# A change to a kernel

A Trainium2 kernel in raw Bass. Each change is traced through the code before it is run; then its result is given, and at the end why.

## The inputs

From the reference program:

~~~python
kernel_name = 'mk_dlrm_tower_d1_rec_r8_c2f529'
~~~

The reference program's inputs, by name, type and shape:

~~~text
dense_ctx: float32 [512, 16]
ids: int32 [512, 39]
tbl_0: float32 [12500, 32]
tbl_1: float32 [12500, 32]
tbl_2: float32 [12500, 32]
tbl_3: float32 [1000, 32]
tbl_4: float32 [1250, 32]
tbl_5: float32 [1000, 32]
tbl_6: float32 [125000, 32]
tbl_7: float32 [1000, 32]
tbl_8: float32 [12500, 32]
tbl_9: float32 [12500, 32]
tbl_10: float32 [125000, 32]
tbl_11: float32 [1000, 32]
tbl_12: float32 [125000, 32]
tbl_13: float32 [12500, 32]
tbl_14: float32 [125000, 32]
tbl_15: float32 [12500, 32]
tbl_16: float32 [12500, 32]
tbl_17: float32 [125000, 32]
tbl_18: float32 [1250, 32]
tbl_19: float32 [1250, 32]
tbl_20: float32 [12500, 32]
tbl_21: float32 [125000, 32]
tbl_22: float32 [1000, 32]
tbl_23: float32 [1000, 32]
tbl_24: float32 [1250, 32]
tbl_25: float32 [1250, 32]
tbl_26: float32 [12500, 32]
tbl_27: float32 [1250, 32]
tbl_28: float32 [1000, 32]
tbl_29: float32 [1250, 32]
tbl_30: float32 [1250, 32]
tbl_31: float32 [1000, 32]
tbl_32: float32 [12500, 32]
tbl_33: float32 [12500, 32]
tbl_34: float32 [12500, 32]
tbl_35: float32 [1000, 32]
tbl_36: float32 [1250, 32]
tbl_37: float32 [1000, 32]
tbl_38: float32 [12500, 32]
W_top1: float32 [416, 512]
b_top1: float32 [512]
W_top2: float32 [512, 256]
b_top2: float32 [256]
W_top3: float32 [256, 1]
L0_rec_W0: float32 [1521, 200]
L0_rec_W1: float32 [3900, 200]
L0_rec_W2: float32 [3900, 200]
L0_rec_b0: float32 [200]
L0_rec_b1: float32 [200]
L0_rec_b2: float32 [200]
~~~

## The kernel

This version passes the check below.

~~~python
from contextlib import ExitStack
import concourse.bass as bass
from concourse import mybir
F32 = mybir.dt.float32
F32R = mybir.dt.float32r
I32 = mybir.dt.int32
U32 = mybir.dt.uint32
ALU = mybir.AluOpType
ACT = mybir.ActivationFunctionType
AX = mybir.AxisListType
BATCH, FIELDS, DIM = 512, 39, 32
HIDDEN, MIX = 100, 200
CONTEXT, TOP1, TOP2 = 16, 512, 256
TOP1_ROWS = HIDDEN + CONTEXT // 4
P = 128
GROUPS, FIELD_TILES = 5, 8
LANES, HIDDEN_TILES = 25, 4
ROWS = GROUPS * LANES
CHUNK_BATCH = 8
CHUNK = CHUNK_BATCH * DIM
CHUNKS = BATCH // CHUNK_BATCH
BLOCKS = CHUNK // P
GATHERS = 3
GATHER = FIELDS * CHUNK_BATCH // GATHERS
assert GATHER * GATHERS == FIELDS * CHUNK_BATCH and GATHER <= P
UNIT = 4
UNITS_OF_LAYER = [FIELD_TILES // UNIT, FIELD_TILES * HIDDEN_TILES // UNIT, FIELD_TILES * HIDDEN_TILES // UNIT]
UNITS_PER_STEP = sum(UNITS_OF_LAYER)
PASSES_PER_STEP = 3
WHOLE = {1: 3}
SPLIT_PER_STEP = UNITS_PER_STEP - len(WHOLE)
SLOTS = 3
ADD, TURN, ACTIVATE = SLOTS, 3, SLOTS + 3
DIRECT_HALVES = [(1,), (1,), (0, 1)]
SUM_BATCH = 4
FINISHED = ACTIVATE + 2 * CHUNK_BATCH // SUM_BATCH
def sums_at(p, distance):
    parts = [(half, b) for half in DIRECT_HALVES[p.layer] for b in range(0, CHUNK_BATCH, SUM_BATCH)]
    k = distance - ACTIVATE - (p.layer < 2)
    return parts[k:k + 1] if k >= 0 else []
LAYER0_AFTER = 5
STEP = [(1, 0, 0, LAYER0_AFTER), (0, 1, 0, UNITS_OF_LAYER[0]), (1, 0, LAYER0_AFTER, UNITS_OF_LAYER[1]),
        (2, -1, 0, UNITS_OF_LAYER[2])]
OPENING = [(0, 0), (0, 1), (1, 0)]
CLOSING = [(1, CHUNKS - 1), (2, CHUNKS - 2), (2, CHUNKS - 1)]
def whole_passes(passes):
    return [(layer, chunk, n) for layer, chunk in passes for n in range(UNITS_OF_LAYER[layer])]
SCHEDULE = whole_passes(OPENING) + [(layer, step + ahead, n) for step in range(1, CHUNKS - 1)
                                    for layer, ahead, first, end in STEP for n in range(first, end)]
SCHEDULE += whole_passes(CLOSING)
POSITION = {unit: k for k, unit in enumerate(SCHEDULE)}
IS_WHOLE = [WHOLE.get(layer) == n for layer, _, n in SCHEDULE]
ORDER = [(layer, chunk) for layer, chunk, n in SCHEDULE if n == UNITS_OF_LAYER[layer] - 1]
NUMBER = {p: n for n, p in enumerate(ORDER)}
LOOP_FIRST = 3
def bank_of(layer, chunk):
    return {(0, 1): 3, (1, 0): 2, (2, CHUNKS - 1): 3}.get((layer, chunk), layer)
class Pass:
    def __init__(self, layer, chunk, like=None):
        self.layer, self.chunk = layer, chunk
        self.fixed = isinstance(chunk, int)
        self.like = chunk if self.fixed else like
        self.units = UNITS_OF_LAYER[layer]
        self.bank = bank_of(layer, chunk) if self.fixed else layer
    def number(self, back=0):
        if self.fixed:
            return NUMBER[self.layer, self.chunk - back]
        return self.chunk * PASSES_PER_STEP + (NUMBER[self.layer, self.like - back] - self.like * PASSES_PER_STEP)
    def before_in_banks(self):
        if not self.fixed:
            return self.number(back=1) + 1
        start = POSITION[self.layer, self.chunk, 0]
        before = [n + 1 for n, p in enumerate(ORDER) if bank_of(*p) == self.bank and POSITION[(*p, 0)] < start]
        return before[-1] if before else None
    def unit(self, n=0):
        first = POSITION[self.layer, self.like, n]
        return first if self.fixed else self.chunk * UNITS_PER_STEP + (first - self.like * UNITS_PER_STEP)
    def all_units(self):
        return self.unit(self.units - 1) + 1
    def whole(self, n):
        return WHOLE.get(self.layer) == n
    def split(self, n, fixed=False):
        first = IS_WHOLE[:POSITION[self.layer, self.like, n]].count(False)
        return first if self.fixed or fixed else self.chunk * SPLIT_PER_STEP + (first - self.like * SPLIT_PER_STEP)
    def slot(self, n):
        return self.split(n, fixed=True) % SLOTS
    def before_in_slot(self, n):
        unit = POSITION[self.layer, self.like, n]
        same = [u for u in range(unit) if IS_WHOLE[u] == self.whole(n)]
        places = 1 if self.whole(n) else SLOTS
        return None if len(same) < places else self.unit(n) + (same[-places] + 1 - unit)
class Run:
    def __init__(self, p, first, end):
        self.p, self.first, self.end = p, first, end
    def ends_pass(self):
        return self.p is not None and self.end == self.p.units
def all_of(layer, chunk):
    return Run(Pass(layer, chunk), 0, UNITS_OF_LAYER[layer])
def step_runs(c, like):
    passes = {layer: Pass(layer, c + ahead, like + ahead) for layer, ahead, _, _ in STEP}
    return [Run(passes[layer], first, end) for layer, _, first, end in STEP]
class Segment:
    def __init__(self, runs, behind=(), ahead=None, fresh=False, pieces=None):
        self.runs, self.behind, self.ahead = runs, list(behind), ahead
        self.fresh, self.pieces = fresh, pieces or {}
    def timeline(self):
        ends, at = {}, -sum(r.end - r.first for r in self.behind)
        for r in self.behind + self.runs:
            at += r.end - r.first
            if r.ends_pass():
                ends[at - 1] = r.p
        units = [(r.p, n) for r in self.runs for n in range(r.first, r.end)]
        following = units[1:] + [(self.ahead, 0) if self.ahead else (None, 0)]
        steps = [(p, n, q, m) for (p, n), (q, m) in zip(units, following)]
        if not self.ahead:
            steps += [(None, 0, None, 0)] * FINISHED
        for k, (p, n, q, m) in enumerate(steps):
            yield p, n, q, m, {k - e: done for e, done in ends.items() if k > e}, self.pieces.get(k, ())
def run_segments(engine, run):
    first, second, third = [all_of(*p) for p in OPENING]
    opening = [first, Run(None, 0, ACTIVATE - 1), second, third]
    run(Segment(opening, (), Pass(1, 1), fresh=True, pieces=PIECES_AFTER))
    run(Segment(step_runs(1, 1), opening, Pass(1, 2)))
    run(Segment(step_runs(2, 2), step_runs(1, 1), Pass(1, 3)))
    with engine.Fori(LOOP_FIRST, CHUNKS - 1 - (SLOTS - 1), SLOTS) as c:
        for s in range(SLOTS):
            like = LOOP_FIRST + s
            run(Segment(step_runs(c + s, like), step_runs(c + s - 1, like - 1), Pass(1, c + s + 1, like + 1)))
    run(Segment([all_of(*p) for p in CLOSING], step_runs(CHUNKS - 2, CHUNKS - 2)))
def pair_runs():
    runs = []
    for g in range(GROUPS):
        for lane in range(3 * FIELD_TILES):
            field = FIELD_TILES * ((g + lane // FIELD_TILES) % GROUPS) + lane % FIELD_TILES
            p = g * LANES + lane
            if runs and runs[-1][0] + runs[-1][2] == p and runs[-1][1] + runs[-1][2] == field:
                runs[-1][2] += 1
            else:
                runs.append([p, field, 1])
    return runs
PAIR_RUNS = pair_runs()
PIECES = [(layer, n) for layer in range(3) for n in range(UNITS_OF_LAYER[layer]) if WHOLE.get(layer) != n]
RAWS = 3
PIECES_BEFORE = range(0, 5)
PIECES_AFTER = {1: range(5, 9), 4: range(9, 11), 5: range(11, 13), 7: range(13, 14), 8: range(14, 15),
                9: range(15, 16), 10: range(16, len(PIECES))}
def split_places(layer, n):
    first = UNIT * (n - (n > WHOLE.get(layer, n)))
    return slice(first, first + UNIT)
def tower(nc, table, context_t, ids, table_start, identity, w0, w0_mirror, w1, w2, biases,
          w_top1, b_top1, w_top2, b_top2, w_top3, out):
    with ExitStack() as whole:
        def sb(stack, name, shape, dt=F32):
            return stack.enter_context(nc.sbuf_tensor(name, shape, dt))
        def sem(name):
            return whole.enter_context(nc.semaphore(name))
        x_rows = nc.dram_tensor("x_rows", (CHUNKS, GROUPS * FIELD_TILES, CHUNK), F32, kind="Internal").ap()
        hidden_rows = [nc.dram_tensor(f"hidden_rows{n}", (HIDDEN, CHUNK), F32, kind="Internal").ap() for n in range(2)]
        w = [sb(whole, f"w{layer}_split", [P, (UNITS_OF_LAYER[layer] - (layer in WHOLE)) * UNIT, 2, MIX], F32R)
             for layer in range(3)]
        w_whole = sb(whole, "w_whole", [P, len(WHOLE), UNIT, MIX])
        mixed = sb(whole, "mixed", [P, 4, BATCH])
        bias = sb(whole, "bias", [P, 3, 2])
        top1_bias = sb(whole, "top1_bias", [P, TOP1 // P])
        top2_bias = sb(whole, "top2_bias", [P, TOP2 // P])
        ident = sb(whole, "ident", [P, P])
        all_ids = sb(whole, "all_ids", [P, CHUNKS, GATHERS], I32)
        first_rows = sb(whole, "first_rows", [P, GATHERS], I32)
        rows_now = sb(whole, "rows_now", [P, GATHERS], I32)
        gathered = sb(whole, "gathered", [P, GATHERS, DIM])
        with ExitStack() as main:
            fields = [None] * SLOTS
            fields[1] = sb(main, "fields1", [P, FIELD_TILES, CHUNK])
            hidden1 = sb(main, "hidden1", [P, HIDDEN_TILES, CHUNK])
            fields[0] = sb(main, "fields0", [P, FIELD_TILES, CHUNK])
            pair = sb(main, "pair", [P, CHUNK])
            z = [sb(main, f"z{n}", [P, UNIT, CHUNK]) for n in range(SLOTS)]
            z_hi = [sb(main, f"z_hi{n}", [P, UNIT, CHUNK], F32R) for n in range(SLOTS)]
            z_lo = [sb(main, f"z_lo{n}", [P, UNIT, CHUNK], F32R) for n in range(SLOTS)]
            z_whole = sb(main, "z_whole", [P, UNIT, CHUNK])
            cross = sb(main, "cross", [P, BLOCKS, MIX])
            total = sb(main, "total", [P, BLOCKS, MIX])
            hidden_out = [sb(main, f"hidden_out{n}", [P, CHUNK]) for n in range(2)]
            hidden2 = [sb(main, "hidden2_0", [P, HIDDEN_TILES, CHUNK])]
            with ExitStack() as opening:
                raw = [sb(opening, f"raw{n}", [P, UNIT, MIX]) for n in range(RAWS)]
            mirror = [z[n + 1][:, :, 0:MIX] for n in range(UNITS_OF_LAYER[0])]
            fields[2] = sb(main, "fields2", [P, FIELD_TILES, CHUNK])
            hidden2 += [sb(main, f"hidden2_{n}", [P, HIDDEN_TILES, CHUNK]) for n in (1, 2)]
        closing = whole.enter_context(ExitStack())
        top1 = sb(closing, "top1", [P, 4, TOP1])
        top2 = sb(closing, "top2", [P, TOP1 // P, TOP2])
        top3 = sb(closing, "top3", [P, TOP2 // P])
        t1 = sb(closing, "t1", [P, TOP1 // P, BATCH])
        t2 = sb(closing, "t2", [P, TOP2 // P, BATCH])
        y_row = sb(closing, "y_row", [P, BATCH])
        mix = [whole.enter_context(nc.psum_tensor(f"mix{n}", [P, BLOCKS, 2 * CHUNK], F32)) for n in range(4)]
        raw_loaded = [sem(f"raw_loaded{n}") for n in range(RAWS)]
        mirror_loaded = sem("mirror_loaded")
        w0_folded = sem("w0_folded")
        whole_loaded = sem("whole_loaded")
        w_hi_made = sem("w_hi_made")
        w_lo_made = sem("w_lo_made")
        small_loaded = sem("small_loaded")
        ids_loaded = sem("ids_loaded")
        padding_zero = sem("padding_zero")
        padding_stored = sem("padding_stored")
        rows_made = sem("rows_made")
        rows_gathered = sem("rows_gathered")
        rows_stored = sem("rows_stored")
        fields_loaded = sem("fields_loaded")
        pair_loaded = sem("pair_loaded")
        products_made = sem("products_made")
        hi_made = sem("hi_made")
        lo_made = sem("lo_made")
        units_mixed = sem("units_mixed")
        cross_copied = sem("cross_copied")
        totals_made = sem("totals_made")
        passes_turned = sem("passes_turned")
        passes_summed = sem("passes_summed")
        hidden_activated = [sem(f"hidden_activated{n}") for n in range(2)]
        hidden_stored = [sem(f"hidden_stored{n}") for n in range(2)]
        hidden_loaded = [sem(f"hidden_loaded{n}") for n in range(2)]
        top1_loaded, top23_loaded = sem("top1_loaded"), sem("top23_loaded")
        t1_mixed, t1_made = sem("t1_mixed"), sem("t1_made")
        t2_mixed, t2_made = sem("t2_mixed"), sem("t2_made")
        y_mixed, y_made, y_stored = sem("y_mixed"), sem("y_made"), sem("y_stored")
        waits_passed = {"sp": sem("sp_waits_passed"), "pool": sem("pool_waits_passed")}
        block = whole.enter_context(nc.Block())
        def wait_alone(engine, name, semaphore, count):
            engine.wait_ge(semaphore, count)
            engine.sem_inc(waits_passed[name], 1)
        def hidden_of(p):
            if p.layer == 1:
                return hidden2[p.like % SLOTS]
            return hidden2[2] if p.fixed and p.chunk == 0 else hidden1
        def turned(p):
            return mix[p.bank][0:HIDDEN, :, 0:CHUNK]
        def t1_bank(m):
            return mix[m // 2][:, m % 2]
        @block.sync
        def _(sp):
            def load_fields(c, like):
                wait_alone(sp, "sp", rows_stored, c * 16 + 16)
                rows = x_rows[bass.ds(c, 1), :, :].rearrange("c (g i) s -> (c g) (i s)", i=FIELD_TILES)
                sp.dma_start(fields[like % SLOTS][0:ROWS].rearrange("p i s -> p (i s)"),
                             rows.unsqueeze(1).to_broadcast([GROUPS, LANES, FIELD_TILES * CHUNK])
                             ).then_inc(fields_loaded, 16)
                for p, f, n in PAIR_RUNS:
                    sp.dma_start(pair[p:p + n, :],
                                 x_rows[bass.ds(c, 1), f:f + n, :].rearrange("c f s -> (c f) s")
                                 ).then_inc(pair_loaded, 16)
            def move_hidden(p, last_user):
                wait_alone(sp, "sp", hidden_activated[p.layer], p.chunk + 1)
                if last_user:
                    wait_alone(sp, "sp", products_made, last_user.all_units())
                if not p.fixed or p.chunk > 0:
                    wait_alone(sp, "sp", hidden_loaded[p.layer], p.chunk * 16)
                sp.dma_start(hidden_rows[p.layer], hidden_out[p.layer][0:HIDDEN, :]).then_inc(hidden_stored[p.layer], 16)
                wait_alone(sp, "sp", hidden_stored[p.layer], p.chunk * 16 + 16)
                rows = hidden_rows[p.layer].rearrange("(l j) s -> l (j s)", j=HIDDEN_TILES)
                sp.dma_start(hidden_of(p)[0:ROWS].rearrange("p j s -> p (j s)"),
                             rows.unsqueeze(0).to_broadcast([GROUPS, LANES, HIDDEN_TILES * CHUNK])
                             ).then_inc(hidden_loaded[p.layer], 16)
            def load_raw(n):
                layer, unit = PIECES[n]
                if n >= RAWS:
                    sp.wait_ge(w_lo_made, n + 1 - RAWS)
                sp.dma_start(raw[n % RAWS][0:ROWS], (w0, w1, w2)[layer][:, unit]).then_inc(raw_loaded[n % RAWS], 16)
            for n in range(UNITS_OF_LAYER[0]):
                load_raw(n)
                sp.dma_start(mirror[n][0:ROWS], w0_mirror[:, n]).then_inc(mirror_loaded, 16)
            load_raw(2)
            for k, layer in enumerate(WHOLE):
                sp.dma_start(w_whole[0:ROWS, k], (w0, w1, w2)[layer][:, WHOLE[layer]]).then_inc(whole_loaded, 16)
            sp.wait_ge(padding_zero, 1)
            sp.dma_start(x_rows[:, FIELDS, :], pair[0:CHUNKS, :]).then_inc(padding_stored, 16)
            for tile, source in [(bias[0:HIDDEN], biases), (top1_bias[:], b_top1), (top2_bias[:], b_top2),
                                 (ident[:], identity), (mixed[HIDDEN:TOP1_ROWS], context_t)]:
                sp.dma_start(tile, source).then_inc(small_loaded, 16)
            for n in range(UNITS_OF_LAYER[0] + 1, 5):
                load_raw(n)
            sp.wait_ge(padding_stored, 16)
            load_fields(0, 0)
            for n in range(5, 9):
                load_raw(n)
            sp.wait_ge(products_made, UNITS_OF_LAYER[0])
            load_fields(1, 1)
            for n in range(9, 14):
                load_raw(n)
            def run(segment):
                step = segment.runs[0].p
                if step.layer == 1 and segment.ahead:
                    last_user = Pass(0, 1) if step.fixed and step.chunk == 1 else Pass(2, step.chunk - 2, step.like - 2)
                    wait_alone(sp, "sp", products_made, last_user.all_units())
                    load_fields(step.chunk + 1, step.like + 1)
                ended = [r.p for r in segment.behind[-1:] + segment.runs[:-1] if r.ends_pass()]
                for p in ended:
                    if p.layer < 2:
                        move_hidden(p, step if p.layer == 0 and step.layer == 1 else None)
                    if p.fixed and (p.layer, p.chunk) == (0, 0):
                        for n in range(14, len(PIECES)):
                            load_raw(n)
                if segment.pieces:
                    sp.wait_ge(w_lo_made, len(PIECES))
                if not segment.ahead:
                    sp.wait_ge(products_made, step.all_units())
                    sp.dma_start(top1[0:TOP1_ROWS], w_top1).then_inc(top1_loaded, 16)
            run_segments(sp, run)
            sp.wait_ge(y_made, 1)
            sp.dma_start(out, y_row[0:1, :]).then_inc(y_stored, 16)
            sp.wait_ge(y_stored, 16)
        @block.gpsimd
        def _(pool):
            pool.wait_ge(ids_loaded, 32)
            with pool.Fori(0, CHUNKS) as c:
                pool.tensor_tensor(rows_now[0:GATHER, :],
                                   all_ids[0:GATHER, bass.ds(c, 1), :].rearrange("p c q -> p (c q)"),
                                   first_rows[0:GATHER, :], ALU.add).then_inc(rows_made, 1)
                wait_alone(pool, "pool", rows_made, c + 1)
                for q in range(GATHERS):
                    pool.indirect_dma_start(
                        out=gathered[0:GATHER, q, :], out_offset=None, in_=table,
                        in_offset=bass.IndirectOffsetOnAxis(ap=rows_now[0:GATHER, q:q + 1].bitcast(U32), axis=0),
                    ).then_inc(rows_gathered, 16)
                wait_alone(pool, "pool", rows_gathered, c * (16 * GATHERS) + 16 * GATHERS)
                pool.dma_start(x_rows[bass.ds(c, 1), 0:FIELDS, :].rearrange("c f (b d) -> (c f b) d", d=DIM)
                               .rearrange("(q p) d -> p q d", p=GATHER),
                               gathered[0:GATHER]).then_inc(rows_stored, 16)
                wait_alone(pool, "pool", rows_stored, c * 16 + 16)
        @block.scalar
        def _(act):
            act.dma_start(all_ids[0:GATHER], ids).then_inc(ids_loaded, 16)
            act.dma_start(first_rows[0:GATHER], table_start).then_inc(ids_loaded, 16)
            def split_weights(pieces):
                for n in pieces:
                    layer, unit = PIECES[n]
                    if layer == 0:
                        act.wait_ge(w0_folded, n + 1)
                    else:
                        act.wait_ge(raw_loaded[n % RAWS], 16 * (n // RAWS) + 16)
                    act.activation(w[layer][0:ROWS, split_places(layer, unit), 0, :], raw[n % RAWS][0:ROWS], ACT.Copy
                                   ).then_inc(w_hi_made, 1)
            def make_hi(p, n):
                act.wait_ge(products_made, p.unit(n) + 1)
                if p.before_in_slot(n) is not None:
                    act.wait_ge(units_mixed, p.before_in_slot(n))
                act.activation(z_hi[p.slot(n)][0:ROWS], z[p.slot(n)][0:ROWS], ACT.Copy).then_inc(hi_made, 1)
            def copy_cross(p):
                act.wait_ge(units_mixed, p.all_units())
                act.activation(cross[:], mix[p.bank][:, :, MIX:2 * MIX], ACT.Copy).then_inc(cross_copied, 1)
            def activate(p):
                act.wait_ge(passes_turned, p.number() + 1)
                if p.layer < 2:
                    if not p.fixed or p.chunk > 0:
                        act.wait_ge(hidden_stored[p.layer], p.chunk * 16)
                    act.activation(hidden_out[p.layer][0:HIDDEN, :], turned(p)[:, 0], ACT.Relu,
                                   bias=bias[0:HIDDEN, p.layer, 0:1]).then_inc(hidden_activated[p.layer], 1)
            def sum_direct(p, half, first):
                row = 2 + half if p.layer == 2 else p.layer
                for b in range(first, first + SUM_BATCH):
                    columns = turned(p)[:, half, DIM * b:DIM * (b + 1)]
                    last = act.activation(columns, columns, ACT.Relu, bias=bias[0:HIDDEN, p.layer, half:half + 1],
                                          accum_out=mixed[0:HIDDEN, row, bass.ds(p.chunk * CHUNK_BATCH + b, 1)])
                if (half, first + SUM_BATCH) == (1, CHUNK_BATCH):
                    last.then_inc(passes_summed, 1)
            def run(segment):
                for p, n, _, _, ended, pieces in segment.timeline():
                    if ACTIVATE in ended:
                        activate(ended[ACTIVATE])
                    if ADD in ended:
                        copy_cross(ended[ADD])
                    if p and not p.whole(n):
                        make_hi(p, n)
                    for distance in sorted(ended, reverse=True):
                        for half, first in sums_at(ended[distance], distance):
                            sum_direct(ended[distance], half, first)
                    split_weights(pieces)
            split_weights(PIECES_BEFORE)
            act.wait_ge(small_loaded, 16 * 5)
            run_segments(act, run)
            act.wait_ge(products_made, CHUNKS * UNITS_PER_STEP)
            act.dma_start(top2[:], w_top2.rearrange("(k p) n -> p k n", p=P)).then_inc(top23_loaded, 16)
            act.dma_start(top3[:], w_top3).then_inc(top23_loaded, 16)
            for m in range(TOP1 // P):
                act.wait_ge(t1_mixed, m + 1)
                act.activation(t1[:, m], t1_bank(m), ACT.Relu, bias=top1_bias[:, m:m + 1]).then_inc(t1_made, 1)
            for m in range(TOP2 // P):
                act.wait_ge(t2_mixed, m + 1)
                act.activation(t2[:, m], mix[2][:, m], ACT.Relu, bias=top2_bias[:, m:m + 1]).then_inc(t2_made, 1)
            act.wait_ge(y_mixed, 1)
            act.activation(y_row[0:1, :], mix[3][0:1, 0, :], ACT.Copy).then_inc(y_made, 1)
        @block.vector
        def _(dve):
            dve.memset(pair[:], 0.0).then_inc(padding_zero, 1)
            for n in range(UNITS_OF_LAYER[0]):
                dve.wait_ge(raw_loaded[n], 16)
                dve.wait_ge(mirror_loaded, 16 * UNITS_OF_LAYER[0])
                dve.tensor_tensor(raw[n][0:ROWS], raw[n][0:ROWS], mirror[n][0:ROWS], ALU.add).then_inc(w0_folded, 1)
            def split_weights(pieces):
                for n in pieces:
                    layer, unit = PIECES[n]
                    split = w[layer][0:ROWS, split_places(layer, unit)]
                    dve.wait_ge(w_hi_made, n + 1)
                    dve.tensor_tensor(split[:, :, 1, :], raw[n % RAWS][0:ROWS], split[:, :, 0, :].bitcast(F32),
                                      ALU.subtract).then_inc(w_lo_made, 1)
            def make_products(p, n):
                j, i = divmod(n * UNIT, FIELD_TILES)
                if p.layer == 0:
                    if n == 0:
                        dve.wait_ge(pair_loaded, p.chunk * (16 * len(PAIR_RUNS)) + 16 * len(PAIR_RUNS))
                        dve.wait_ge(fields_loaded, p.chunk * 16 + 16)
                    other = pair[0:ROWS, :]
                else:
                    if n == 0:
                        dve.wait_ge(hidden_loaded[p.layer - 1], p.chunk * 16 + 16)
                    other = hidden_of(Pass(p.layer - 1, p.chunk, p.like))[0:ROWS, j, :]
                if p.whole(n):
                    if p.before_in_slot(n) is not None:
                        dve.wait_ge(units_mixed, p.before_in_slot(n))
                elif not p.fixed or p.split(n) >= SLOTS:
                    dve.wait_ge(lo_made, p.split(n) + 1 - SLOTS)
                place = z_whole if p.whole(n) else z[p.slot(n)]
                dve.tensor_tensor(place[0:ROWS], fields[p.like % SLOTS][0:ROWS, i:i + UNIT, :],
                                  other.unsqueeze(1).to_broadcast([ROWS, UNIT, CHUNK]),
                                  ALU.mult).then_inc(products_made, 1)
            def make_lo(p, n):
                dve.wait_ge(hi_made, p.split(n) + 1)
                if p.before_in_slot(n) is not None:
                    dve.wait_ge(units_mixed, p.before_in_slot(n))
                dve.tensor_tensor(z_lo[p.slot(n)][0:ROWS], z[p.slot(n)][0:ROWS],
                                  z_hi[p.slot(n)][0:ROWS].bitcast(F32), ALU.subtract).then_inc(lo_made, 1)
            def add_cross(p):
                dve.wait_ge(cross_copied, p.number() + 1)
                if not p.fixed or p.number() > 0:
                    dve.wait_ge(passes_turned, p.number())
                dve.tensor_tensor(total[:], mix[p.bank][:, :, 0:MIX], cross[:], ALU.add).then_inc(totals_made, 1)
            def run(segment):
                if segment.fresh:
                    make_products(segment.runs[0].p, 0)
                for p, n, q, m, ended, pieces in segment.timeline():
                    if q:
                        make_products(q, m)
                    if ADD in ended:
                        add_cross(ended[ADD])
                    if p and not p.whole(n):
                        make_lo(p, n)
                    split_weights(pieces)
            split_weights(PIECES_BEFORE)
            run_segments(dve, run)
        @block.tensor
        def _(pe):
            def mix_unit(p, n):
                if n == 0 and p.before_in_banks() is not None:
                    pe.wait_ge(passes_summed, p.before_in_banks())
                if p.fixed and p.chunk == 0 and not p.whole(n):
                    pe.wait_ge(w_lo_made, PIECES.index((p.layer, n)) + 1)
                if p.whole(n):
                    pe.wait_ge(products_made, p.unit(n) + 1)
                    if p.fixed:
                        pe.wait_ge(whole_loaded, 16 * len(WHOLE))
                    for k in range(UNIT):
                        for b in range(BLOCKS):
                            mm = pe.matmul(mix[p.bank][:, b, 0:MIX], z_whole[0:ROWS, k, P * b:P * (b + 1)],
                                           w_whole[0:ROWS, list(WHOLE).index(p.layer), k, :], start=False,
                                           stop=(n == p.units - 1 and k == UNIT - 1), skip_group_check=True)
                    mm.then_inc(units_mixed, 1)
                    return
                weights = w[p.layer][0:ROWS, split_places(p.layer, n)]
                for made, part, columns in ((hi_made, z_hi, 2), (lo_made, z_lo, 1)):
                    pe.wait_ge(made, p.split(n) + 1)
                    for k in range(UNIT):
                        for b in range(BLOCKS):
                            mm = pe.matmul(mix[p.bank][:, b, 0:columns * MIX],
                                           part[p.slot(n)][0:ROWS, k, P * b:P * (b + 1)],
                                           weights[:, k, 0:columns, :].rearrange("p c n -> p (c n)"),
                                           start=(n == 0 and k == 0 and part is z_hi),
                                           stop=(n == p.units - 1 and k == UNIT - 1 and part is z_lo),
                                           skip_group_check=True)
                mm.then_inc(units_mixed, 1)
            def turn(p):
                pe.wait_ge(totals_made, p.number() + 1)
                for b in range(BLOCKS):
                    for half in range(2):
                        last = pe.transpose(turned(p)[:, half, P * b:P * (b + 1)],
                                            total[:, b, HIDDEN * half:HIDDEN * (half + 1)], ident[:])
                last.then_inc(passes_turned, 1)
            def run(segment):
                for p, n, _, _, ended, pieces in segment.timeline():
                    if TURN in ended:
                        turn(ended[TURN])
                    if p:
                        mix_unit(p, n)
            pe.wait_ge(small_loaded, 16 * 5)
            run_segments(pe, run)
            pe.wait_ge(top1_loaded, 16)
            pe.wait_ge(passes_summed, NUMBER[1, CHUNKS - 1] + 1)
            for m in range(TOP1 // P):
                for k in range(2):
                    pe.matmul(t1_bank(m), top1[0:TOP1_ROWS, k, P * m:P * (m + 1)], mixed[0:TOP1_ROWS, k, :],
                              start=(k == 0), stop=False)
            pe.wait_ge(passes_summed, len(ORDER))
            for m in range(TOP1 // P):
                for k in range(2, 4):
                    mm = pe.matmul(t1_bank(m), top1[0:TOP1_ROWS, k, P * m:P * (m + 1)], mixed[0:TOP1_ROWS, k, :],
                                   start=False, stop=(k == 3))
                mm.then_inc(t1_mixed, 1)
            pe.wait_ge(top23_loaded, 16 * 2)
            for m in range(TOP2 // P):
                for k in range(TOP1 // P):
                    if m == 0:
                        pe.wait_ge(t1_made, k + 1)
                    mm = pe.matmul(mix[2][:, m], top2[:, k, P * m:P * (m + 1)], t1[:, k], start=(k == 0),
                                   stop=(k == TOP1 // P - 1))
                mm.then_inc(t2_mixed, 1)
            for k in range(TOP2 // P):
                pe.wait_ge(t2_made, k + 1)
                mm = pe.matmul(mix[3][0:1, 0, :], top3[:, k:k + 1], t2[:, k], start=(k == 0), stop=(k == TOP2 // P - 1))
            mm.then_inc(y_mixed, 1)
def lay_out(inputs):
    import numpy as np
    def given(name):
        return np.asarray(inputs[name])
    tables = [given(f"tbl_{f}") for f in range(FIELDS)]
    starts = np.cumsum([0] + [t.shape[0] for t in tables[:-1]]).astype(np.int32)
    by_row = np.repeat(starts, CHUNK_BATCH).reshape(GATHERS, GATHER)
    by_chunk = given("ids").reshape(CHUNKS, CHUNK_BATCH, FIELDS).transpose(0, 2, 1).reshape(CHUNKS, GATHERS, GATHER)
    arrays = {
        "table": np.concatenate(tables),
        "context_t": np.ascontiguousarray(given("dense_ctx").T.reshape(4, -1, BATCH).transpose(1, 0, 2)),
        "ids": np.ascontiguousarray(by_chunk.transpose(2, 0, 1)),
        "table_start": np.ascontiguousarray(by_row.T),
        "identity": np.eye(P, dtype=np.float32),
    }
    raw = given("L0_rec_W0").reshape(FIELDS, FIELDS, MIX)
    w0 = np.zeros((ROWS, FIELD_TILES, MIX), raw.dtype)
    w0_mirror = np.zeros_like(w0)
    for g in range(GROUPS):
        m = slice(FIELD_TILES * g, min(FIELD_TILES * (g + 1), FIELDS))
        for turn in range(3):
            other = (g + turn) % GROUPS
            n = slice(FIELD_TILES * other, min(FIELD_TILES * (other + 1), FIELDS))
            p = g * LANES + turn * FIELD_TILES
            rows = slice(p, p + n.stop - n.start)
            w0[rows, 0:m.stop - m.start] = raw[m, n].transpose(1, 0, 2)
            if turn:
                w0_mirror[rows, 0:m.stop - m.start] = raw[n, m]
    arrays["w0"], arrays["w0_mirror"] = (a.reshape(ROWS, -1, UNIT, MIX) for a in (w0, w0_mirror))
    for layer in (1, 2):
        raw = given(f"L0_rec_W{layer}").reshape(FIELDS, HIDDEN, MIX)
        padded = np.zeros((GROUPS * FIELD_TILES, HIDDEN, MIX), raw.dtype)
        padded[:FIELDS] = raw
        tiled = padded.reshape(GROUPS, FIELD_TILES, LANES, HIDDEN_TILES, MIX).transpose(0, 2, 3, 1, 4)
        arrays[f"w{layer}"] = np.ascontiguousarray(tiled.reshape(ROWS, -1, UNIT, MIX))
    biases = np.stack([given(f"L0_rec_b{n}") for n in range(3)])
    arrays["biases"] = np.ascontiguousarray(biases.reshape(3, 2, HIDDEN).transpose(2, 0, 1))
    raw = given("W_top1")
    of_mixed, of_context = (a.reshape(4, -1, TOP1) for a in (raw[:4 * HIDDEN], raw[4 * HIDDEN:]))
    arrays["w_top1"] = np.ascontiguousarray(np.concatenate([of_mixed, of_context], axis=1).transpose(1, 0, 2))
    arrays["b_top1"] = np.ascontiguousarray(given("b_top1").reshape(TOP1 // P, P).T)
    arrays["w_top2"] = given("W_top2")
    arrays["b_top2"] = np.ascontiguousarray(given("b_top2").reshape(TOP2 // P, P).T)
    arrays["w_top3"] = np.ascontiguousarray(given("W_top3").reshape(TOP2 // P, P).T)
    return arrays
def kernel(**inputs):
    import concourse.bacc as bacc
    from concourse.bass_utils import run_bass_kernel_spmd
    nc = bacc.Bacc("TRN2", target_bir_lowering=False, num_devices=1)
    arrays = lay_out(inputs)
    aps = {name: nc.dram_tensor(name, a.shape, mybir.dt.from_np(a.dtype), kind="ExternalInput").ap()
           for name, a in arrays.items()}
    out = nc.dram_tensor("out", (BATCH, 1), F32, kind="ExternalOutput").ap()
    tower(nc, out=out.rearrange("b one -> one b"), **aps)
    result = run_bass_kernel_spmd(nc, [arrays], core_ids=[0])
    return result.results[0]["out"]
~~~

## The check

Each version is built for the chip and then run in the instruction-level simulator with its race detector on. The run must end, and the outputs must be finite and agree with the reference within bounds. A version can fail by a data race, a semaphore race, a deadlock, NaN or inf, wrong values, a read of memory that it has not written, or a refusal by the build. The simulator fills memory that was never written with NaN and refuses most reads of bytes that still belong to an earlier tile.

## Change 1, to the kernel above

~~~diff
--- before.py
+++ after.py
@@ -23,8 +23,16 @@
 GATHERS = 3
 GATHER = FIELDS * CHUNK_BATCH // GATHERS
 assert GATHER * GATHERS == FIELDS * CHUNK_BATCH and GATHER <= P
+DISTANCES = FIELDS // 2 + 1
+TURNS = 3
+PARTNER_TILES = (DISTANCES + TURNS - 1) // TURNS
+PAIR_ROWS = TURNS * FIELDS
+REPEATED = TURNS * PARTNER_TILES - 1
+assert FIELDS % 2 == 1 and PAIR_ROWS <= P and FIELDS + REPEATED >= GROUPS * FIELD_TILES
 UNIT = 4
-UNITS_OF_LAYER = [FIELD_TILES // UNIT, FIELD_TILES * HIDDEN_TILES // UNIT, FIELD_TILES * HIDDEN_TILES // UNIT]
+TILES_OF_LAYER = [PARTNER_TILES, FIELD_TILES * HIDDEN_TILES, FIELD_TILES * HIDDEN_TILES]
+ROWS_OF_LAYER = [PAIR_ROWS, ROWS, ROWS]
+UNITS_OF_LAYER = [(tiles + UNIT - 1) // UNIT for tiles in TILES_OF_LAYER]
 UNITS_PER_STEP = sum(UNITS_OF_LAYER)
 PASSES_PER_STEP = 3
 WHOLE = {1: 3}
@@ -53,6 +61,8 @@
 ORDER = [(layer, chunk) for layer, chunk, n in SCHEDULE if n == UNITS_OF_LAYER[layer] - 1]
 NUMBER = {p: n for n, p in enumerate(ORDER)}
 LOOP_FIRST = 3
+def tiles_in(layer, n):
+    return min(UNIT, TILES_OF_LAYER[layer] - UNIT * n)
 def bank_of(layer, chunk):
     return {(0, 1): 3, (1, 0): 2, (2, CHUNKS - 1): 3}.get((layer, chunk), layer)
 class Pass:
@@ -127,18 +137,6 @@
             like = LOOP_FIRST + s
             run(Segment(step_runs(c + s, like), step_runs(c + s - 1, like - 1), Pass(1, c + s + 1, like + 1)))
     run(Segment([all_of(*p) for p in CLOSING], step_runs(CHUNKS - 2, CHUNKS - 2)))
-def pair_runs():
-    runs = []
-    for g in range(GROUPS):
-        for lane in range(3 * FIELD_TILES):
-            field = FIELD_TILES * ((g + lane // FIELD_TILES) % GROUPS) + lane % FIELD_TILES
-            p = g * LANES + lane
-            if runs and runs[-1][0] + runs[-1][2] == p and runs[-1][1] + runs[-1][2] == field:
-                runs[-1][2] += 1
-            else:
-                runs.append([p, field, 1])
-    return runs
-PAIR_RUNS = pair_runs()
 PIECES = [(layer, n) for layer in range(3) for n in range(UNITS_OF_LAYER[layer]) if WHOLE.get(layer) != n]
 RAWS = 3
 PIECES_BEFORE = range(0, 5)
@@ -146,7 +144,7 @@
                 9: range(15, 16), 10: range(16, len(PIECES))}
 def split_places(layer, n):
     first = UNIT * (n - (n > WHOLE.get(layer, n)))
-    return slice(first, first + UNIT)
+    return slice(first, first + tiles_in(layer, n))
 def tower(nc, table, context_t, ids, table_start, identity, w0, w0_mirror, w1, w2, biases,
           w_top1, b_top1, w_top2, b_top2, w_top3, out):
     with ExitStack() as whole:
@@ -154,9 +152,9 @@
             return stack.enter_context(nc.sbuf_tensor(name, shape, dt))
         def sem(name):
             return whole.enter_context(nc.semaphore(name))
-        x_rows = nc.dram_tensor("x_rows", (CHUNKS, GROUPS * FIELD_TILES, CHUNK), F32, kind="Internal").ap()
+        x_rows = nc.dram_tensor("x_rows", (CHUNKS, FIELDS + REPEATED, CHUNK), F32, kind="Internal").ap()
         hidden_rows = [nc.dram_tensor(f"hidden_rows{n}", (HIDDEN, CHUNK), F32, kind="Internal").ap() for n in range(2)]
-        w = [sb(whole, f"w{layer}_split", [P, (UNITS_OF_LAYER[layer] - (layer in WHOLE)) * UNIT, 2, MIX], F32R)
+        w = [sb(whole, f"w{layer}_split", [P, TILES_OF_LAYER[layer] - (layer in WHOLE) * UNIT, 2, MIX], F32R)
              for layer in range(3)]
         w_whole = sb(whole, "w_whole", [P, len(WHOLE), UNIT, MIX])
         mixed = sb(whole, "mixed", [P, 4, BATCH])
@@ -173,7 +171,8 @@
             fields[1] = sb(main, "fields1", [P, FIELD_TILES, CHUNK])
             hidden1 = sb(main, "hidden1", [P, HIDDEN_TILES, CHUNK])
             fields[0] = sb(main, "fields0", [P, FIELD_TILES, CHUNK])
-            pair = sb(main, "pair", [P, CHUNK])
+            single = sb(main, "single", [P, CHUNK])
+            partners = sb(main, "partners", [P, PARTNER_TILES - UNIT, CHUNK])
             z = [sb(main, f"z{n}", [P, UNIT, CHUNK]) for n in range(SLOTS)]
             z_hi = [sb(main, f"z_hi{n}", [P, UNIT, CHUNK], F32R) for n in range(SLOTS)]
             z_lo = [sb(main, f"z_lo{n}", [P, UNIT, CHUNK], F32R) for n in range(SLOTS)]
@@ -203,13 +202,11 @@
         w_lo_made = sem("w_lo_made")
         small_loaded = sem("small_loaded")
         ids_loaded = sem("ids_loaded")
-        padding_zero = sem("padding_zero")
-        padding_stored = sem("padding_stored")
         rows_made = sem("rows_made")
         rows_gathered = sem("rows_gathered")
         rows_stored = sem("rows_stored")
         fields_loaded = sem("fields_loaded")
-        pair_loaded = sem("pair_loaded")
+        pairs_loaded = sem("pairs_loaded")
         products_made = sem("products_made")
         hi_made = sem("hi_made")
         lo_made = sem("lo_made")
@@ -234,6 +231,10 @@
             if p.layer == 1:
                 return hidden2[p.like % SLOTS]
             return hidden2[2] if p.fixed and p.chunk == 0 else hidden1
+        def partner_tiles(c, like):
+            return hidden2[0 if isinstance(c, int) and c == 1 else like % SLOTS], partners
+        def unit_area(p, n):
+            return slice(0, ROWS_OF_LAYER[p.layer]), slice(0, tiles_in(p.layer, n))
         def turned(p):
             return mix[p.bank][0:HIDDEN, :, 0:CHUNK]
         def t1_bank(m):
@@ -241,15 +242,20 @@
         @block.sync
         def _(sp):
             def load_fields(c, like):
-                wait_alone(sp, "sp", rows_stored, c * 16 + 16)
-                rows = x_rows[bass.ds(c, 1), :, :].rearrange("c (g i) s -> (c g) (i s)", i=FIELD_TILES)
+                wait_alone(sp, "sp", rows_stored, c * 48 + 48)
+                rows = x_rows[bass.ds(c, 1), 0:GROUPS * FIELD_TILES, :].rearrange("c (g i) s -> (c g) (i s)", i=FIELD_TILES)
                 sp.dma_start(fields[like % SLOTS][0:ROWS].rearrange("p i s -> p (i s)"),
                              rows.unsqueeze(1).to_broadcast([GROUPS, LANES, FIELD_TILES * CHUNK])
                              ).then_inc(fields_loaded, 16)
-                for p, f, n in PAIR_RUNS:
-                    sp.dma_start(pair[p:p + n, :],
-                                 x_rows[bass.ds(c, 1), f:f + n, :].rearrange("c f s -> (c f) s")
-                                 ).then_inc(pair_loaded, 16)
+                sp.dma_start(single[0:PAIR_ROWS, :],
+                             x_rows[bass.ds(c, 1), 0:FIELDS, :].to_broadcast([TURNS, FIELDS, CHUNK])
+                             ).then_inc(pairs_loaded, 16)
+                for n, tiles in enumerate(partner_tiles(c, like)):
+                    count = tiles_in(0, n)
+                    first = x_rows[bass.ds(c, 1), UNIT * n:UNIT * n + count, :]
+                    source = bass.AP(tensor=first.tensor, offset=first.offset,
+                                     ap=[[PARTNER_TILES * CHUNK, TURNS], [CHUNK, FIELDS], [1, count * CHUNK]])
+                    sp.dma_start(tiles[0:PAIR_ROWS].rearrange("p i s -> p (i s)"), source).then_inc(pairs_loaded, 16)
             def move_hidden(p, last_user):
                 wait_alone(sp, "sp", hidden_activated[p.layer], p.chunk + 1)
                 if last_user:
@@ -266,21 +272,22 @@
                 layer, unit = PIECES[n]
                 if n >= RAWS:
                     sp.wait_ge(w_lo_made, n + 1 - RAWS)
-                sp.dma_start(raw[n % RAWS][0:ROWS], (w0, w1, w2)[layer][:, unit]).then_inc(raw_loaded[n % RAWS], 16)
+                tiles = slice(UNIT * unit, UNIT * unit + tiles_in(layer, unit))
+                sp.dma_start(raw[n % RAWS][0:ROWS_OF_LAYER[layer], 0:tiles_in(layer, unit)],
+                             (w0, w1, w2)[layer][:, tiles]).then_inc(raw_loaded[n % RAWS], 16)
             for n in range(UNITS_OF_LAYER[0]):
                 load_raw(n)
-                sp.dma_start(mirror[n][0:ROWS], w0_mirror[:, n]).then_inc(mirror_loaded, 16)
+                sp.dma_start(mirror[n][0:PAIR_ROWS, 0:tiles_in(0, n)], w0_mirror[:, UNIT * n:UNIT * n + tiles_in(0, n)]
+                             ).then_inc(mirror_loaded, 16)
             load_raw(2)
             for k, layer in enumerate(WHOLE):
-                sp.dma_start(w_whole[0:ROWS, k], (w0, w1, w2)[layer][:, WHOLE[layer]]).then_inc(whole_loaded, 16)
-            sp.wait_ge(padding_zero, 1)
-            sp.dma_start(x_rows[:, FIELDS, :], pair[0:CHUNKS, :]).then_inc(padding_stored, 16)
+                sp.dma_start(w_whole[0:ROWS, k], (w0, w1, w2)[layer][:, UNIT * WHOLE[layer]:UNIT * WHOLE[layer] + UNIT]
+                             ).then_inc(whole_loaded, 16)
             for tile, source in [(bias[0:HIDDEN], biases), (top1_bias[:], b_top1), (top2_bias[:], b_top2),
                                  (ident[:], identity), (mixed[HIDDEN:TOP1_ROWS], context_t)]:
                 sp.dma_start(tile, source).then_inc(small_loaded, 16)
             for n in range(UNITS_OF_LAYER[0] + 1, 5):
                 load_raw(n)
-            sp.wait_ge(padding_stored, 16)
             load_fields(0, 0)
             for n in range(5, 9):
                 load_raw(n)
@@ -291,7 +298,7 @@
             def run(segment):
                 step = segment.runs[0].p
                 if step.layer == 1 and segment.ahead:
-                    last_user = Pass(0, 1) if step.fixed and step.chunk == 1 else Pass(2, step.chunk - 2, step.like - 2)
+                    last_user = Pass(1, 0) if step.fixed and step.chunk == 1 else Pass(2, step.chunk - 2, step.like - 2)
                     wait_alone(sp, "sp", products_made, last_user.all_units())
                     load_fields(step.chunk + 1, step.like + 1)
                 ended = [r.p for r in segment.behind[-1:] + segment.runs[:-1] if r.ends_pass()]
@@ -327,7 +334,12 @@
                 pool.dma_start(x_rows[bass.ds(c, 1), 0:FIELDS, :].rearrange("c f (b d) -> (c f b) d", d=DIM)
                                .rearrange("(q p) d -> p q d", p=GATHER),
                                gathered[0:GATHER]).then_inc(rows_stored, 16)
-                wait_alone(pool, "pool", rows_stored, c * 16 + 16)
+                whole_gather = GATHER // CHUNK_BATCH
+                for q, count in enumerate((whole_gather, REPEATED - whole_gather)):
+                    first = FIELDS + whole_gather * q
+                    pool.dma_start(x_rows[bass.ds(c, 1), first:first + count, :].rearrange("c f (b d) -> (c f b) d", d=DIM),
+                                   gathered[0:count * CHUNK_BATCH, q, :]).then_inc(rows_stored, 16)
+                wait_alone(pool, "pool", rows_stored, c * 48 + 48)
         @block.scalar
         def _(act):
             act.dma_start(all_ids[0:GATHER], ids).then_inc(ids_loaded, 16)
@@ -339,13 +351,15 @@
                         act.wait_ge(w0_folded, n + 1)
                     else:
                         act.wait_ge(raw_loaded[n % RAWS], 16 * (n // RAWS) + 16)
-                    act.activation(w[layer][0:ROWS, split_places(layer, unit), 0, :], raw[n % RAWS][0:ROWS], ACT.Copy
-                                   ).then_inc(w_hi_made, 1)
+                    rows = slice(0, ROWS_OF_LAYER[layer])
+                    act.activation(w[layer][rows, split_places(layer, unit), 0, :],
+                                   raw[n % RAWS][rows, 0:tiles_in(layer, unit)], ACT.Copy).then_inc(w_hi_made, 1)
             def make_hi(p, n):
                 act.wait_ge(products_made, p.unit(n) + 1)
                 if p.before_in_slot(n) is not None:
                     act.wait_ge(units_mixed, p.before_in_slot(n))
-                act.activation(z_hi[p.slot(n)][0:ROWS], z[p.slot(n)][0:ROWS], ACT.Copy).then_inc(hi_made, 1)
+                act.activation(z_hi[p.slot(n)][unit_area(p, n)], z[p.slot(n)][unit_area(p, n)], ACT.Copy
+                               ).then_inc(hi_made, 1)
             def copy_cross(p):
                 act.wait_ge(units_mixed, p.all_units())
                 act.activation(cross[:], mix[p.bank][:, :, MIX:2 * MIX], ACT.Copy).then_inc(cross_copied, 1)
@@ -392,28 +406,31 @@
             act.activation(y_row[0:1, :], mix[3][0:1, 0, :], ACT.Copy).then_inc(y_made, 1)
         @block.vector
         def _(dve):
-            dve.memset(pair[:], 0.0).then_inc(padding_zero, 1)
             for n in range(UNITS_OF_LAYER[0]):
                 dve.wait_ge(raw_loaded[n], 16)
                 dve.wait_ge(mirror_loaded, 16 * UNITS_OF_LAYER[0])
-                dve.tensor_tensor(raw[n][0:ROWS], raw[n][0:ROWS], mirror[n][0:ROWS], ALU.add).then_inc(w0_folded, 1)
+                area = slice(0, PAIR_ROWS), slice(0, tiles_in(0, n))
+                dve.tensor_tensor(raw[n][area], raw[n][area], mirror[n][area], ALU.add).then_inc(w0_folded, 1)
             def split_weights(pieces):
                 for n in pieces:
                     layer, unit = PIECES[n]
-                    split = w[layer][0:ROWS, split_places(layer, unit)]
+                    rows = slice(0, ROWS_OF_LAYER[layer])
+                    split = w[layer][rows, split_places(layer, unit)]
                     dve.wait_ge(w_hi_made, n + 1)
-                    dve.tensor_tensor(split[:, :, 1, :], raw[n % RAWS][0:ROWS], split[:, :, 0, :].bitcast(F32),
-                                      ALU.subtract).then_inc(w_lo_made, 1)
+                    dve.tensor_tensor(split[:, :, 1, :], raw[n % RAWS][rows, 0:tiles_in(layer, unit)],
+                                      split[:, :, 0, :].bitcast(F32), ALU.subtract).then_inc(w_lo_made, 1)
             def make_products(p, n):
                 j, i = divmod(n * UNIT, FIELD_TILES)
                 if p.layer == 0:
                     if n == 0:
-                        dve.wait_ge(pair_loaded, p.chunk * (16 * len(PAIR_RUNS)) + 16 * len(PAIR_RUNS))
-                        dve.wait_ge(fields_loaded, p.chunk * 16 + 16)
-                    other = pair[0:ROWS, :]
+                        dve.wait_ge(pairs_loaded, p.chunk * 48 + 48)
+                    factors, other = partner_tiles(p.chunk, p.like)[n][unit_area(p, n)], single[0:PAIR_ROWS, :]
                 else:
                     if n == 0:
+                        if p.layer == 1:
+                            dve.wait_ge(fields_loaded, p.chunk * 16 + 16)
                         dve.wait_ge(hidden_loaded[p.layer - 1], p.chunk * 16 + 16)
+                    factors = fields[p.like % SLOTS][0:ROWS, i:i + UNIT, :]
                     other = hidden_of(Pass(p.layer - 1, p.chunk, p.like))[0:ROWS, j, :]
                 if p.whole(n):
                     if p.before_in_slot(n) is not None:
@@ -421,15 +438,17 @@
                 elif not p.fixed or p.split(n) >= SLOTS:
                     dve.wait_ge(lo_made, p.split(n) + 1 - SLOTS)
                 place = z_whole if p.whole(n) else z[p.slot(n)]
-                dve.tensor_tensor(place[0:ROWS], fields[p.like % SLOTS][0:ROWS, i:i + UNIT, :],
-                                  other.unsqueeze(1).to_broadcast([ROWS, UNIT, CHUNK]),
+                rows, tiles = unit_area(p, n)
+                dve.tensor_tensor(place[rows, tiles], factors,
+                                  other.unsqueeze(1).to_broadcast([rows.stop, tiles.stop, CHUNK]),
                                   ALU.mult).then_inc(products_made, 1)
             def make_lo(p, n):
                 dve.wait_ge(hi_made, p.split(n) + 1)
                 if p.before_in_slot(n) is not None:
                     dve.wait_ge(units_mixed, p.before_in_slot(n))
-                dve.tensor_tensor(z_lo[p.slot(n)][0:ROWS], z[p.slot(n)][0:ROWS],
-                                  z_hi[p.slot(n)][0:ROWS].bitcast(F32), ALU.subtract).then_inc(lo_made, 1)
+                area = unit_area(p, n)
+                dve.tensor_tensor(z_lo[p.slot(n)][area], z[p.slot(n)][area], z_hi[p.slot(n)][area].bitcast(F32),
+                                  ALU.subtract).then_inc(lo_made, 1)
             def add_cross(p):
                 dve.wait_ge(cross_copied, p.number() + 1)
                 if not p.fixed or p.number() > 0:
@@ -466,16 +485,18 @@
                                            stop=(n == p.units - 1 and k == UNIT - 1), skip_group_check=True)
                     mm.then_inc(units_mixed, 1)
                     return
-                weights = w[p.layer][0:ROWS, split_places(p.layer, n)]
+                rows = slice(0, ROWS_OF_LAYER[p.layer])
+                weights = w[p.layer][rows, split_places(p.layer, n)]
+                last_tile = tiles_in(p.layer, n) - 1
                 for made, part, columns in ((hi_made, z_hi, 2), (lo_made, z_lo, 1)):
                     pe.wait_ge(made, p.split(n) + 1)
-                    for k in range(UNIT):
+                    for k in range(last_tile + 1):
                         for b in range(BLOCKS):
                             mm = pe.matmul(mix[p.bank][:, b, 0:columns * MIX],
-                                           part[p.slot(n)][0:ROWS, k, P * b:P * (b + 1)],
+                                           part[p.slot(n)][rows, k, P * b:P * (b + 1)],
                                            weights[:, k, 0:columns, :].rearrange("p c n -> p (c n)"),
                                            start=(n == 0 and k == 0 and part is z_hi),
-                                           stop=(n == p.units - 1 and k == UNIT - 1 and part is z_lo),
+                                           stop=(n == p.units - 1 and k == last_tile and part is z_lo),
                                            skip_group_check=True)
                 mm.then_inc(units_mixed, 1)
             def turn(p):
@@ -533,25 +554,22 @@
         "identity": np.eye(P, dtype=np.float32),
     }
     raw = given("L0_rec_W0").reshape(FIELDS, FIELDS, MIX)
-    w0 = np.zeros((ROWS, FIELD_TILES, MIX), raw.dtype)
+    w0 = np.zeros((TURNS, FIELDS, PARTNER_TILES, MIX), raw.dtype)
     w0_mirror = np.zeros_like(w0)
-    for g in range(GROUPS):
-        m = slice(FIELD_TILES * g, min(FIELD_TILES * (g + 1), FIELDS))
-        for turn in range(3):
-            other = (g + turn) % GROUPS
-            n = slice(FIELD_TILES * other, min(FIELD_TILES * (other + 1), FIELDS))
-            p = g * LANES + turn * FIELD_TILES
-            rows = slice(p, p + n.stop - n.start)
-            w0[rows, 0:m.stop - m.start] = raw[m, n].transpose(1, 0, 2)
-            if turn:
-                w0_mirror[rows, 0:m.stop - m.start] = raw[n, m]
-    arrays["w0"], arrays["w0_mirror"] = (a.reshape(ROWS, -1, UNIT, MIX) for a in (w0, w0_mirror))
+    m = np.arange(FIELDS)
+    for distance in range(DISTANCES):
+        turn, tile = divmod(distance, PARTNER_TILES)
+        partner = (m + distance) % FIELDS
+        w0[turn, :, tile] = raw[m, partner]
+        if distance:
+            w0_mirror[turn, :, tile] = raw[partner, m]
+    arrays["w0"], arrays["w0_mirror"] = (a.reshape(PAIR_ROWS, PARTNER_TILES, MIX) for a in (w0, w0_mirror))
     for layer in (1, 2):
         raw = given(f"L0_rec_W{layer}").reshape(FIELDS, HIDDEN, MIX)
         padded = np.zeros((GROUPS * FIELD_TILES, HIDDEN, MIX), raw.dtype)
         padded[:FIELDS] = raw
         tiled = padded.reshape(GROUPS, FIELD_TILES, LANES, HIDDEN_TILES, MIX).transpose(0, 2, 3, 1, 4)
-        arrays[f"w{layer}"] = np.ascontiguousarray(tiled.reshape(ROWS, -1, UNIT, MIX))
+        arrays[f"w{layer}"] = np.ascontiguousarray(tiled.reshape(ROWS, -1, MIX))
     biases = np.stack([given(f"L0_rec_b{n}") for n in range(3)])
     arrays["biases"] = np.ascontiguousarray(biases.reshape(3, 2, HIDDEN).transpose(2, 0, 1))
     raw = given("W_top1")
~~~

### Trace

1. The diff, hunk by hunk.
- Constants: `DISTANCES` 20, `PARTNER_TILES` 7, `PAIR_ROWS` 117, `REPEATED` 20; `TILES_OF_LAYER` and `ROWS_OF_LAYER` added; `tiles_in` added.
- `pair_runs` removed; `split_places` shortened for a short unit.
- `x_rows` has 59 rows per chunk; `w0_split` has 7 tiles; `pair` becomes `single`; `partners` is new.
- `padding_zero` and `padding_stored` removed; `pair_loaded` becomes `pairs_loaded`.
- `partner_tiles` and `unit_area` added; `hidden2` slots double as partner storage.
- `load_fields`: waits 48 per chunk; one load of `fields`, one of `single`, two of partner tiles.
- `load_raw`, mirror and whole-weight loads: new source slices.
- `last_user` at step 1 becomes `Pass(1, 0)`.
- Pool: two more stores, 48 per chunk.
- Scalar, vector and tensor code: areas by layer; the `fields_loaded` wait moves from layer 0 to layer 1.
- Host layout: `w0` by circular distance.

2. Schedule. Units are (7+3)//4 = 2, 8 and 8, as before, so `SCHEDULE`, slots, banks and `PIECES` (17 entries) keep their values. `split_places(0, 1)` gives 4:7, which fits 7 tiles. Layer 1 keeps 32-4 = 28 tiles.

3. Pair arithmetic. Distances 0 to 19 cover each unordered pair of 39 fields once, plus the squares. Turn t, tile i is distance 7t+i; turn 2, tile 6 is distance 20, whose weights stay zero. Each such pair folds `raw[m, partner]` and `raw[partner, m]`; distance 0 has no mirror. The products are symmetric, so the sum is the same.

4. Does the hand-built source stay inside a chunk? For n=1 the greatest row is 4 + 14 + 38 + 2 = 58, the last of 59. For n=0 it is 14 + 38 + 3 = 55. The partition order (turn, field) matches the destination's 117 rows. Repeated source elements are harmless in a DMA. The offset comes from the same `bass.ds` slice as the other loads.

5. Are rows 39 to 58 written? A gather holds 104/8 = 13 fields. The first extra store writes rows 39 to 51 from `gathered[0:104, 0]`, the second rows 52 to 58 from `gathered[0:56, 1]`, fields 13 to 19. All three stores finish before the Pool wait at c*48+48, and the same figure gates `load_fields`. Row 39 in `fields` now holds field 0 instead of zero, but `padded` has zero weights there for layers 1 and 2. The removed memset guarded only that padding.

6. Partner storage. Chunks 0 and 1 use `hidden2[0]`; `load_fields(1, 1)` waits for `products_made` 2, when both products of (0,0) are done. Chunk 2 uses `hidden2[2]`, last read by layer 1 of chunk 0; the new wait on `Pass(1, 0).all_units()` covers it. Chunk 3 uses `hidden2[0]`, freed by `Pass(2, 0)`. A middle step c loads slot (c+1)%3, freed by `Pass(2, c-2)`. `single` and `partners` are freed by (0,c) products, which precede that pass in the schedule. The later layer-1 hidden load into the same slot follows activation of a pass scheduled after the partner products. These uses close.

7. Overlap of `raw` with later tensors. `raw` takes 9600 bytes; `fields2` takes 8192, `hidden2_1` the next 4096, so `hidden2_2` begins past `raw`. `hidden2_0` is allocated before `raw`. Chunk 1's special choice of `hidden2[0]` avoids the overlap. Chunk 2 loads after `w_lo_made` reaches 17.

8. Space is near the limit, in bytes per partition. Persistent: 67*1600 = 107200, 3200, 8192, 24, 16, 8, 512, 768, 12, 12, 384, giving 120328. Main: fields 24576, hidden1 4096, single 1024, partners 3072, z family 36864, `z_whole` 4096, cross and total 3200, hidden_out 2048, hidden2 12288, giving 91264. The sum is 211592 against about 212,800. It fits by about 1,200.

9. Operands. `z_hi` and `z_lo` are written and read over the same `unit_area`, and the matmul loop stops at `last_tile`, 2 for layer 0 unit 1. Stationary columns remain 128 and output columns 400 or 200. Partition counts of 117 start at 0. `raw`, mirror, and both split operands use the same 117 rows and tile count. Nothing unwritten is read.

10. `pairs_loaded`. Chunk c adds three times 16, and the wait is for the full 48(c+1). Before chunk c+1 adds to it, SP has waited for products scheduled after (0,c), and those products sit behind this wait. Thus chunks never mix here.

11. `fields_loaded`. Does the same hold after the wait moved? In the old code layer 0 ran `dve.wait_ge(fields_loaded, p.chunk * 16 + 16)` before its first product. Now it runs only under `if p.layer == 1`. Take chunk 0: SP issues fields load 0, then the pair loads. DVE waits `pairs_loaded` 48 and makes two products, reading `single`, `hidden2[0]` and `partners`. SP's `products_made` 2 is then met and `load_fields(1, 1)` issues fields load 1 with `.then_inc(fields_loaded, 16)`. Up to here no engine has waited for fields load 0.

12. Could completion of the pair loads imply completion of the fields load issued before them on the same queue? The Trainium skill's "DMA: Bandwidth & Descriptors" says completion is not FIFO per issuing engine, and that two in-flight DMAs sharing one semaphore can let a wait pass early. A wait on `rows_stored` for chunk 1 concerns Pool stores only. Nothing orders load 0's increments before load 1's.

13. Consequence at (1,0): DVE waits `fields_loaded` 16, while up to 32 increments from loads 0 and 1 may be arriving. Either load, or a mixture, can meet it.

14. Steady state: SP at step c waits `Pass(2, c-2).all_units()`, then adds load c+1. DVE's wait for 16c+16 stands before the first product of (1,c), which comes just after that last layer-2 product. So SP can issue load c+1 before DVE has waited for load c. At c=3 the wait is for 64 and load 4 may contribute. The flaw repeats on each chunk up to 62; chunk 63 has no later load.

15. Weighing. Index arithmetic, storage lifetimes, initialization and space close. The removed layer-0 wait had also kept successive `fields_loaded` increments apart; it leaves a wait that two different DMAs can meet, first at chunk 0. That is a semaphore fault, so a semaphore race is the expected first report. The residual doubt is whether the detector orders two DMAs of one queue.

Verdict before the run: it fails with a semaphore race (chance of passing: 17 in 100).

### Result

The version failed with a semaphore race.

~~~text
SemaphoreRace: DVE (I-1997) waits for semaphore $113 fields_loaded >= 16, which can be met by SP (I-69) (incremented it to 16) and also by SP (I-84) (incremented it to 32): on hardware the wait may pass after either.
~~~

## Trying a fix

Steps 11 to 13 found this: SP (I-69) is fields load 0, SP (I-84) load 1, and DVE (I-1997) the wait at (1,0). `load_fields` must keep each load's increments behind all earlier loads' increments, also in the steady state of step 14, leaving DVE's later wait in place.

~~~diff
--- before.py
+++ after.py
@@ -244,4 +244,6 @@
             def load_fields(c, like):
                 wait_alone(sp, "sp", rows_stored, c * 48 + 48)
+                if like > 0:
+                    wait_alone(sp, "sp", fields_loaded, c * 16)
                 rows = x_rows[bass.ds(c, 1), 0:GROUPS * FIELD_TILES, :].rearrange("c (g i) s -> (c g) (i s)", i=FIELD_TILES)
                 sp.dma_start(fields[like % SLOTS][0:ROWS].rearrange("p i s -> p (i s)"),
~~~

Load c now starts only after SP has seen all 16c earlier increments, so it cannot help meet DVE's wait for 16c. This is the form `move_hidden` already uses for `hidden_loaded`. SP waits only for its own issued loads, so no deadlock arises, and the buffers do not grow. The remaining risk is a fault hidden so far, in partner storage, the hand-built source or the tight space; the trace's arithmetic on these holds. Chance of passing: 85 in 100.

The patched version passed the check.

The run confirms that an SP wait for `c * 16` before each later fields load separates the increments; it was not made on a chip. The patch cures the fault and keeps DVE's wait at layer 1. It gives up having two fields loads in flight at once, and SP's later loads queue behind that wait. One `fields_loaded` semaphore per slot would be another place to mend, at the price of counts per slot.

## Why change 1 failed

The rule that decides is the Trainium skill's, in "DMA: Bandwidth & Descriptors": two DMAs in flight on one semaphore can fill each other's count, and completion is not FIFO per issuing engine. Before the change, DVE's wait stood ahead of the layer-0 products for which SP waited, directly or through later ones, so each fields load had landed before the next was issued.

On a chip. The failing version was not run there.

The trace in hindsight. The trace's forecast was right. Step 11 decided it by following the `fields_loaded` wait to `if p.layer == 1` and finding that load 1 is issued before any engine has waited for load 0. Step 15's doubt, "whether the detector orders two DMAs of one queue", is settled: it does not order them here. The pass of the patched version, which adds only a wait on SP, supports the closings of steps 3 to 10 in the simulator. The space total, 120328 + 91264 = 211592 bytes, stands.

One sentence of step 5 is false: the removed memset did not guard only the padding row of `x_rows`. The old `PAIR_RUNS` filled 24 of the 25 lanes of each group, and the layer-0 product read `pair[0:ROWS, :]`, so the memset also supplied the 25th lane. Its removal is still harmless, because `single` is loaded over all 117 rows that are read. Step 10 is loose for chunk 0: the products SP waits for before load 1 are those of (0, 0) itself, which also stand behind the wait, so its conclusion holds.

To carry over. When a wait moves to a later consumer, check whether a product or other signal before its new place lets the producer issue the next DMA on the same semaphore, because the old wait may have been what kept the two loads' increments apart.
